# A change to a kernel

A Trainium2 kernel in raw Bass. Each change is traced through the code before it is run; then its result is given, and at the end why.

## The inputs

The reference program's inputs, by name, type and shape:

~~~text
x: float32 [128, 32, 128]
itok_B_0_15: int32 [128]
itok_B_0_8: int32 [128]
L0_cond_weights: float32 [16, 128, 128]
L0_cond_b: float32 [16, 128]
L0_ffn_w_router: float32 [16, 128]
L0_ffn_gate_up_proj: float32 [16, 128, 512]
L0_ffn_down_proj: float32 [16, 256, 128]
L0_ffn_w_gate: float32 [256, 128]
L0_ffn_w_up: float32 [256, 128]
L0_ffn_w_down: float32 [128, 256]
L1_cond_W1: float32 [10, 128, 32]
L1_cond_b1: float32 [10, 32]
L1_cond_W2: float32 [10, 32, 128]
L1_cond_b2: float32 [10, 128]
L1_cond_gamma: float32 [10, 128]
L1_cond_beta: float32 [10, 128]
L1_ffn_router_w: float32 [128, 8]
L1_ffn_w1: float32 [8, 128, 512]
L1_ffn_b1: float32 [8, 512]
L1_ffn_w2: float32 [8, 512, 128]
L1_ffn_b2: float32 [8, 128]
L1_ffn_sw1: float32 [128, 512]
L1_ffn_sb1: float32 [512]
L1_ffn_sw2: float32 [512, 128]
L1_ffn_sb2: float32 [128]
~~~

## The kernel

This version passes the check below. Parts that the changes do not touch are left out, as marked.

~~~python
import concourse.bass as bass
from concourse import mybir
from contextlib import ExitStack
def adaln_moe_two_layers(
    nc: bass.Bass,
    x: bass.AP,
    subj: bass.AP,
    lang: bass.AP,
    c0_w: bass.AP,
    c0_b: bass.AP,
    f0_router: bass.AP,
    f0_gate_up: bass.AP,
    f0_down: bass.AP,
    f0_sh_gate: bass.AP,
    f0_sh_up: bass.AP,
    f0_sh_down: bass.AP,
    c1_w1: bass.AP,
    c1_b1: bass.AP,
    c1_w2: bass.AP,
    c1_b2: bass.AP,
    c1_gamma: bass.AP,
    c1_beta: bass.AP,
# ... lines 23 to 32 left out
):
# ... lines 34 to 37 left out
    ALU = mybir.AluOpType
    ACT = mybir.ActivationFunctionType
    AX = mybir.AxisListType
    ds = bass.ds
    P = 128
    T, H = x.shape
    B = subj.shape[1]
    S = T // B
    NSUB = c0_w.shape[0]
    E0, _, F0x2 = f0_gate_up.shape
    F0 = F0x2 // 2
    C0 = F0 // P
    NLANG = c1_b2.shape[0]
    A = c1_w1.shape[1] // NLANG
    E1, _, F1 = f1_w1.shape
    C1 = F1 // P
    TOP_K = 2
    CAP = min(max(4, -(-TOP_K * 5 * T // (4 * E1))), T)
    SHARED_SCALE = 0.1
    LN_EPS = 1e-5
    BIG = 2.0 ** 120
    TINY = 1.1920929e-07
    FLOOR = -87.0
    NT = T // P
    G = 4
    NG = NT // G
    GB = G * P // S
    GP = G * P
    QB = P // S
    NLATE = 2
    NBLK = NT + E0 - 1
    NBLKP = -(-NBLK // 4) * 4
    U = 2
    UP = U * P
    GPE = CAP // UP
    NSF = 2
    NQ = E1 * GPE
    ROW = H + 2
    FAR = 65536
    DROP = 16384
    HID = NLANG * A
    NCH = -(-HID // P)
    TAIL = HID - (NCH - 1) * P
    LASTK = TAIL + NLANG
    KROWS = [P] * (NCH - 1) + [LASTK]
    assert CAP % UP == 0 and TAIL % 32 == 0 and NG % 2 == 0 and E1 % 2 == 0 and GPE % 2 == 1
    rows0 = nc.dram_tensor("rows0", (NBLKP * P, ROW), fp32).ap()
    back0 = nc.dram_tensor("back0", (T, H), fp32).ap()
    rows1 = nc.dram_tensor("rows1", (E1 * CAP, ROW), fp32).ap()
    back1 = nc.dram_tensor("back1", (TOP_K * T, H), fp32).ap()
    back1b = nc.dram_tensor("back1b", (T, H), fp32).ap()
# ... lines 89 to 96 left out
    with ctx:
        def sb(name, shape, dt=fp32):
            return ctx.enter_context(nc.sbuf_tensor(name, shape, dt))
        def sem(name):
            return ctx.enter_context(nc.semaphore(name))
        acc = sb("acc", [P, NT, H])
        featT = sb("featT", [P, T])
        disp = sb("disp", [P, NT, ROW])
        with ExitStack() as layer0:
            def sb0(name, shape, dt=fp32):
                return layer0.enter_context(nc.sbuf_tensor(name, shape, dt))
# ... lines 108 to 110 left out
            with nc.sbuf_tensor("w_raw", [P, E0 * F0x2], fp32) as w_raw:
# ... lines 112 to 127 left out
        NX = GPE
        grp_x = [sb(f"grp_x{k}", [P, U, ROW]) for k in range(NX)]
        grp_y = [sb(f"grp_y{k}", [P, U, H]) for k in range(NX)]
        xh = [sb(f"xh{k}", [P, GP], fp32r) for k in range(2)]
        xl = [sb(f"xl{k}", [P, GP], fp32r) for k in range(2)]
        used = (2 * NG + 4 + 2) * GP + 10 * F1 + 2 * NX * ROW + 2 * NX * H + 4 * GP + 2 * NCH * P
        sb("spare", [P, NSUB * H + E0 * (C0 * H + 2 * F0x2) - used])
        shg = sb("shg", [P, F0])
        shu = sb("shu", [P, F0])
        shd = sb("shd", [P, C0, H])
        rt0 = sb("rt0", [P, E0])
        rt1 = sb("rt1", [P, E1])
        c0bs = sb("c0bs", [NSUB, H])
        gam = sb("gam", [NLANG, H])
        bet = sb("bet", [NLANG, H])
        a_w1 = sb("a_w1", [P, NCH * P])
        a_w2 = sb("a_w2", [P, NCH, H])
        a_b1 = sb("a_b1", [P, NCH])
        sw1 = sb("sw1", [P, F1])
        sw2 = sb("sw2", [P, C1, H])
        sb1 = sb("sb1", [P, C1])
# ... lines 149 to 157 left out
        blk_y = [act0[:, s * H:(s + 1) * H] for s in range(4)]
        blk_i = [sb(f"blk_i{s}", [P, 1], i32) for s in range(8)]
        blk_xh = [sb(f"blk_xh{k}", [P, P], fp32r) for k in range(2)]
        blk_xl = [sb(f"blk_xl{k}", [P, P], fp32r) for k in range(2)]
        blk_s = [act0[:, 4 * H + k * F0:4 * H + (k + 1) * F0] for k in range(2)]
        blk_a = [act1[:, k * F0:(k + 1) * F0] for k in range(2)]
        blk_aT = [act1[:, (2 + k) * F0:(3 + k) * F0] for k in range(2)]
        grp_i = [sb(f"grp_i{k}", [P, U], i32) for k in range(2 * NX)]
        zrow = sb("zrow", [P, 1032])
        ident = sb("ident", [P, P])
        tri = sb("tri", [P, P], bf16)
        ones_b = sb("ones_b", [P, P], bf16)
        codes = sb("codes", [P, NT])
        subjI = sb("subjI", [NSUB, B], i32)
        langI = sb("langI", [NLANG, B], i32)
        w0off = sb("w0off", [1, B], i32)
        rowI = sb("rowI", [P, 1], i32)
        rowF = sb("rowF", [P, 1])
        colL = sb("colL", [NLANG, NCH * P])
# ... lines 177 to 183 left out
        RT = NT // 4
        assert RT % G == 0
        W = NT * E0
        assert W == NT * TOP_K * E1 and W == 512
        lg = sb("lg", [P, W])
        t1 = sb("t1", [P, W])
        t2 = sb("t2", [P, W])
# ... lines 191 to 194 left out
        before = sb("before", [P, E1], bf16)
        keep = sb("keep", [P, W])
        NR = NT // RT
        KQ = E0 * RT
# ... lines 199 to 229 left out
        PS = [ctx.enter_context(nc.psum_tensor(f"PS{i}", [P, 512], fp32)) for i in range(8)]
# ... lines 231 to 295 left out
        b_var = sem("b_var")
        b_std = sem("b_std")
        b_nb = sem("b_nb")
        b_nm = sem("b_nm")
        b_nt = sem("b_nt")
        b_xn = sem("b_xn")
        b_lg = sem("b_lg")
        b_lc = sem("b_lc")
        b_rk = sem("b_rk")
        b_bt = sem("b_bt")
        b_tk = sem("b_tk")
        ex_in = sem("ex_in")
        ex_out = sem("ex_out")
        mk1 = sem("mk1")
        pe_rank1 = sem("pe_rank1")
        slots1 = sem("slots1")
        codes0 = sem("codes0")
        codes1 = sem("codes1")
        sc1 = [[sem(f"sc1_{k}{h}") for h in range(2)] for k in range(2)]
# ... lines 315 to 342 left out
        mm = nc.tensor.matmul
        def flat(a):
            return a.rearrange("p i h -> p (i h)")
        def at(ap, i):
            return ap[i] if isinstance(i, int) else ap[ds(i, 1)].squeeze(0)
        def residual(ops, eng, n):
            eng.wait_ge(y0_ld[n % 4], 16 * (n // 4 + 1))
            a = acc[:, n * G:(n + 1) * G, :]
            ops.tensor_tensor(a, a, y0g[n % 4][:, :, :], ALU.add).then_inc(x1_done, 1)
        round_tiles = [RT] * (NT // RT - 3) + [G] * (3 * RT // G)
        first_tiles = [sum(round_tiles[:r]) for r in range(len(round_tiles))]
        NR1 = len(round_tiles)
        last_groups = [(i0 + n) // G - 1 for i0, n in zip(first_tiles, round_tiles)]
        assert RT == 2 * G and NG == 8
        def round_of(a, r):
            i0 = first_tiles[r]
            quarter = a[:, i0 // RT * RT * E1:(i0 // RT + 1) * RT * E1].rearrange("p (e i) -> p e i", i=RT)
            return quarter[:, :, i0 % RT:i0 % RT + round_tiles[r]]
        def split_rounds(n):
            return range(max(n - 3, 0) * (E0 // 2) // (NG - 2), max(n - 2, 0) * (E0 // 2) // (NG - 2))
        def tile(buf, i):
            return buf[:, i * P:(i + 1) * P]
        @block.sync
        def _(sp):
# ... lines 367 to 371 left out
            for dst, src in ((c0bs[:, :], c0_b), (gam[:, :], c1_gamma), (bet[:, :], c1_beta),
                             (rt0[:, :], f0_router), (rt1[:, :], f1_router)):
                sp.dma_start(dst, src).then_inc(ld_tab, 16)
            for g in range(2, NG):
# ... lines 376 to 408 left out
            def load_block(j, s, first=False):
                if not first:
                    sp.wait_ge(e_ac, j - 3)
                sp.dma_start(blk_x[s][:, :], at(rows0_b, j)).then_inc(bx_ld[s], 16)
# ... lines 413 to 428 left out
            def load_weights(e, k, split=None):
                if split is not None:
                    sp.wait_ge(w_sp, split)
                sp.dma_start(w1r[k][:, :], at(f1_w1, e)).then_inc(w_ld[k], 16)
            def load_rest(e, k, free_at=None):
                if free_at is not None:
                    sp.wait_ge(q_oc, free_at)
                sp.dma_start(w2r[k][:, :, :], at(f1_w2, e).rearrange("(c p) h -> p c h", p=P)).then_inc(wb_ld[k], 16)
                sp.dma_start(b1r[k][:, :], at(f1_b1, e)).then_inc(wb_ld[k], 16)
                sp.dma_start(b2r[k][:, :], f1_b2[ds(e, 1), :].partition_broadcast(P)).then_inc(wb_ld[k], 16)
            def load_group(m, k, first=False):
                if not first:
                    sp.wait_ge(q_xt, m - (NX - 1))
                    sp.wait_ge(q_ix, m - (NX - 1))
                sp.dma_start(grp_x[k][:, :, :], at(rows1_q, m)).then_inc(gx_ld[k], 16)
# ... lines 444 to 480 left out
        def _(pool):
            gp = nc.gpsimd
            gp.memset(ident[:, :], 0.0).then_inc(poolk, 1)
            pool.wait_ge(poolk, 1)
            gp.affine_select(out=ident[:, :], in_=ident[:, :], compare_op=ALU.not_equal, fill=1.0,
# ... lines 486 to 509 left out
            pool.wait_ge(poolk, 18)
            gp.tensor_copy(disp[:, :, H:H + 1], codes[:, :].unsqueeze(2)).then_inc(codes0, 1)
            pool.wait_ge(zero0, 16 * (NBLKP // 4))
            pool.wait_ge(codes0, 1)
# ... lines 514 to 536 left out
            HT = NT // 2
            for k in range(TOP_K):
                for t in range(NT):
                    if k == 0 and t in first_tiles:
                        r = first_tiles.index(t)
                        pool.wait_ge(slots1, r + 1)
                        pool.wait_ge(b_tk, (t + round_tiles[r]) // G)
                    if k == 1 and t == 0:
                        pool.wait_ge(slots1, NR1 + 1)
# ... lines 546 to 551 left out
            def scatter(q, v, back, last):
                k = v % NX
                pool.wait_ge(q_oc, q + 1)
                pool.sem_inc(pool_turn)
                for u in range(U):
                    gp.indirect_dma_start(back, bass.IndirectOffsetOnAxis(ap=grp_i[v % (2 * NX)][:, u:u + 1], axis=0),
                                          grp_y[k][:, u, :], None, bounds_check=last,
                                          oob_is_err=False).then_inc(gy_st[k], 16)
# ... lines 560 to 563 left out
            for q in range(NQ - 2 * GPE, NQ):
                if q < NQ - GPE:
                    scatter(q, q, back1, last_row)
                else:
                    scatter(q, q, back1b, last_token)
            for k in range(NX):
                pool.wait_ge(gy_st[k], 16 * U * (NQ // NX))
        @block.scalar
        def _(eng):
            sc = nc.scalar
            def cp(dst, src):
                return sc.activation(dst, src, ACT.Copy)
            eng.dma_start(c0w[:, :].rearrange("p (s h) -> p s h", s=NSUB),
                          c0_w.rearrange("s p h -> p s h")).then_inc(ld_c0w, 16)
            eng.preload_act_table(ACT.Sigmoid)
            def copy_x(n):
                eng.wait_ge(pe_xt, n + 1)
                cp(xT[n % 2][:, :], PS[0][:, :]).then_inc(xT_done, 1)
            def sigmoid(r):
                eng.wait_ge(mx0, r + 1)
                sc.activation(disp[:, r * RT:(r + 1) * RT, H + 1], m1[:, r * RT:(r + 1) * RT],
                              ACT.Sigmoid).then_inc(scored, 1)
            copy_x(0)
            for n in range(NG + 1):
                if n < NG:
# ... lines 589 to 592 left out
                    for b in range(QB):
                        eng.wait_ge(pe_c, QB * n + b + 1)
                        cp(condS[b * S:(b + 1) * S, :, :],
                           PS[1 + b][0:S, :].rearrange("p (i h) -> p i h", h=H)).then_inc(condA, 1)
                if n >= 1:
                    eng.wait_ge(pe_tok, n)
                    cp(disp[:, (n - 1) * G:n * G, 0:H],
                       PS[7][:, :].rearrange("p (i h) -> p i h", h=H)).then_inc(tok_done, 1)
                    for r in split_rounds(n):
                        eng.wait_ge(g_ld[r], 16)
                        for e in (2 * r, 2 * r + 1):
                            cp(w_guh[:, e * F0x2:(e + 1) * F0x2],
                               w_raw[:, e * F0x2:(e + 1) * F0x2]).then_inc(g_hi, 1)
            sigmoid(NR - 1)
            eng.preload_act_table(ACT.Silu)
            def shared0_silu(n):
                for c in range(C0):
                    eng.wait_ge(pe_gu, 2 * C0 * n + 2 * c + 1)
                    if n >= 1:
                        eng.wait_ge(act_done, C0 * (n - 1) + c + 1)
                    sc.activation(sil[:, c, :], PS[2 * c][:, :], ACT.Silu).then_inc(sil_done, 1)
            for n in range(NG - NLATE):
                shared0_silu(n)
            def copy_xT(j, k):
                eng.wait_ge(e_xt, j + 1)
                cp(blk_xh[k][:, :], PS[5 + k][:, 0:P]).then_inc(e_xc, 1)
            def silu(j, k, s):
                eng.wait_ge(e_gu, j + 1)
                sc.activation(blk_s[k][:, :], PS[k][:, 0:F0], ACT.Silu,
                              scale=blk_x[s][:, H + 1:H + 2]).then_inc(e_sl, 1)
            def copy_aT(j, k):
                eng.wait_ge(e_ta, j + 1)
                cp(blk_aT[k][:, :], PS[2 + k][:, 0:F0]).then_inc(e_at, 1)
            def act_stage(j, k, s, first=False, last=False):
                if not last:
                    copy_xT(j + 1, 1 - k)
                silu(j, k, s)
                if not first:
                    copy_aT(j - 1, 1 - k)
# ... lines 632 to 638 left out
                act_stage(j, j % 2, j % 4, last=j == NBLKP - 1)
            copy_aT(NBLKP - 1, (NBLKP - 1) % 2)
            for n in range(NG - NLATE, NG):
                shared0_silu(n)
            eng.wait_ge(ld_l1, 16 * (2 * (NCH - 1) + 8))
            def copy_x1(n):
                eng.wait_ge(b_xt, n + 1)
                cp(xh[n % 2][:, :], PS[0][:, :]).then_inc(b_xc, 1)
            def copy_rows(m):
                eng.wait_ge(b_bt, m + 1)
                cp(disp[:, m * G:(m + 1) * G, 0:H],
                   PS[6][:, :].rearrange("p (i h) -> p i h", h=H)).then_inc(b_tk, 1)
            def shared1_silu(n):
                for c in range(C1):
                    eng.wait_ge(s_gu, C1 * n + c + 1)
                    eng.wait_ge(b_w2, NG)
                    if n >= 2:
                        eng.wait_ge(s_dn, n - 1)
                    sc.activation(act[n % 2][:, c, :], PS[c][:, :], ACT.Silu,
                                  bias=sb1[:, c:c + 1]).then_inc(s_sl, 1)
            def split_high(n):
                eng.wait_ge(b_xn, n + 1)
                eng.wait_ge(b_w1, NCH * min(NG - 1 + n, NG))
                if n >= 2:
                    eng.wait_ge(s_gu, C1 * (n - 1))
                cp(xh[n % 2][:, :], featT[:, n * GP:(n + 1) * GP]).then_inc(s_hi, 1)
            copy_x1(0)
            for n in range(NG + 2):
# ... lines 667 to 674 left out
                            eng.wait_ge(b_w2, n - 1)
                        sc.activation(act[n % 2][0:KROWS[c], c, :], PS[1 + c][0:KROWS[c], :], ACT.Relu,
                                      bias=a_b1[0:KROWS[c], c:c + 1]).then_inc(b_rl, 1)
                if 1 <= n < NG + 1:
                    k = (n - 1) % 2
                    eng.wait_ge(b_var, n)
                    sc.activation(rstd[k][:, :], mv[:, :, 1], ACT.Sqrt, bias=epsc[:, :]).then_inc(b_std, 1)
                if n == NG + 1:
                    shared1_silu(0)
                if 3 <= n:
                    copy_rows(n - 3)
                if 1 <= n < NG + 1:
                    eng.wait_ge(b_nb, n)
                    for i in range(G):
                        ins = sc.activation(nrm[k][:, i, :], nrm[k][:, i, :], ACT.Identity,
                                            scale=rstd[k][:, i:i + 1], bias=nmr[k][:, i:i + 1])
                    ins.then_inc(b_nm, 1)
                if n == NG:
                    eng.preload_act_table(ACT.Silu)
            copy_rows(NG - 1)
            split_high(1)
            split_high(2)
            for n in range(1, NG):
                shared1_silu(n)
                if n + 2 < NG:
                    split_high(n + 2)
                if n == 2:
# ... lines 702 to 704 left out
            def q_copy(q, k):
                eng.wait_ge(q_xt, q + 1)
                cp(xh[k][:, 0:UP], PS[0][:, 0:UP]).then_inc(q_xc, 1)
            def q_silu(q, k, e, biases=None):
                if biases is not None:
                    eng.wait_ge(wb_ld[e], biases)
                for c in range(C1):
                    if c % 2 == 0:
                        eng.wait_ge(q_gu, q * (C1 // 2) + (c // 2 + 1))
                    sc.activation(act[k][:, c, 0:UP], PS[1 + k * (C1 // 2) + c // 2][:, (c % 2) * UP:(c % 2 + 1) * UP],
                                  ACT.Silu, bias=b1r[e][:, c:c + 1]).then_inc(q_sl, 1)
            def q_stage(q, b, it48=0, last=False):
                if not last:
                    q_copy(q + 1, (b + 1) % 2)
                q_silu(q, b % 2, b // GPE % 2,
                       it48 + (b // (2 * GPE) + 1) * 48 if b % GPE == 0 else None)
            q_copy(0, 0)
            q_stage(0, 0)
# ... lines 723 to 725 left out
            def scale_second(g):
                eng.wait_ge(fy_ld[g], 16 * TOP_K)
                for i in range(G):
                    ins = sc.activation(back[1][g][:, i, :], back[1][g][:, i, :], ACT.Copy,
                                        scale=wk[:, 1, g * G + i:g * G + i + 1])
                ins.then_inc(f_sc, 1)
            def scale_first(g):
                for i in range(G):
                    ins = sc.activation(back[0][g][:, i, :], back[0][g][:, i, :], ACT.Copy,
                                        scale=wk[:, 0, g * G + i:g * G + i + 1])
                ins.then_inc(f_sc, 1)
# ... lines 737 to 751 left out
        def _(dve):
            v = nc.vector
            chain = [0]
            def link(ins):
                chain[0] += 1
                ins.then_inc(dch, 1)
                dve.wait_ge(dch, chain[0])
            def bc(ap, shape):
                return ap.to_broadcast(shape)
# ... lines 761 to 778 left out
            v.engine_nop().then_inc(dve_ready, 1)
            def first_max(vals, ne, keys, out, i0, n):
                shape = [P, n, ne]
                w3 = lambda a: a[:, i0 * ne:(i0 + n) * ne].rearrange("p (i e) -> p i e", e=ne)
                top, best = m1[:, i0:i0 + n], m3[:, i0:i0 + n]
                link(v.tensor_reduce(top, w3(vals), AX.X, ALU.max))
                link(v.tensor_tensor(w3(keys), w3(vals), bc(top.unsqueeze(2), shape), ALU.is_equal))
                link(v.tensor_tensor(w3(keys), w3(keys), bc(revE[:, E0 - ne:E0].unsqueeze(1), shape), ALU.mult))
                link(v.tensor_reduce(best, w3(keys), AX.X, ALU.max))
                link(v.tensor_tensor(out.rearrange("p i e -> p e i"), w3(keys).rearrange("p i e -> p e i"),
                                     bc(best.unsqueeze(1), [P, ne, n]), ALU.is_equal))
# ... lines 790 to 792 left out
            def own(a, r):
                return et(a[:, r * KQ:(r + 1) * KQ], RT)
            def first_expert(r):
                first_max(lg, E0, t1, own(mask, r).rearrange("p e i -> p i e"), r * RT, RT)
                v.engine_nop().then_inc(mx0, 1)
                both = slice(r * KQ, (r + 1) * KQ)
                link(v.tensor_tensor_scan(seen[:, both], rst1[:, :], mask[:, both], 0.0, ALU.mult, ALU.add))
                v.engine_nop().then_inc(mk0, 1)
            over = [P, E0, RT]
            def read_rank(r):
                dve.wait_ge(pe_rank0, r + 1)
                total, later = (page[0], page[7])[r % 2], (page[7], page[0])[r % 2]
                link(v.tensor_tensor(later, total, PS[6][:, 3 * P:3 * P + E0], ALU.add))
                link(v.tensor_tensor(et(rank, RT), et(PS[6][:, 2 * P:3 * P], RT), bc(total.unsqueeze(2), over), ALU.add))
                v.engine_nop().then_inc(rk0, 1)
# ... lines 808 to 838 left out
            for n in range(NG + 1):
# ... lines 840 to 856 left out
                if n >= 1:
                    dve.wait_ge(pe_l, n)
                    v.tensor_copy(lg[:, m * G * E0:n * G * E0], PS[6][:, 0:G * E0]).then_inc(lg_done, 1)
                    if n * G % RT == 0:
                        dve.wait_ge(lg_done, n)
                        first_expert(n * G // RT - 1)
            def glu0(n):
                for c in range(C0):
                    dve.wait_ge(sil_done, C0 * n + c + 1)
                    dve.wait_ge(pe_gu, 2 * C0 * n + 2 * c + 2)
                    if n >= 2:
                        dve.wait_ge(pe_dn, n - 1)
                    v.tensor_tensor(act[n % 2][:, c, :], PS[2 * c + 1][:, :], sil[:, c, :],
                                    ALU.mult).then_inc(act_done, 1)
            def add0(n):
                dve.wait_ge(pe_dn, n + 1)
                a = acc[:, n * G:(n + 1) * G, :]
                v.tensor_tensor(a, a, PS[4][:, :].rearrange("p (i h) -> p i h", h=H), ALU.add).then_inc(acc0, 1)
# ... lines 875 to 880 left out
            def low_half(e):
                cols = slice(e * F0x2, (e + 1) * F0x2)
                dve.wait_ge(g_hi, e + 1)
                v.tensor_tensor(w_gul[:, cols], w_raw[:, cols], w_guh[:, cols].bitcast(fp32),
                                ALU.subtract).then_inc(g_lo, 1)
# ... lines 886 to 896 left out
            def index(c, turn):
                dve.wait_ge(bx_ld[c % 4], turn * 32 + (c // 4 + 1) * 16)
                v.tensor_scalar(blk_i[c][:, :], blk_x[c % 4][:, H:H + 1], -1.0, float(FAR), ALU.mult,
                                ALU.add).then_inc(e_ix, 1)
            def low(j, k):
                dve.wait_ge(e_xc, j + 1)
                v.tensor_tensor(blk_xl[k][:, :], PS[5 + k][:, 0:P], blk_xh[k][:, :].bitcast(fp32),
                                ALU.subtract).then_inc(e_xl, 1)
            def glu(j, k, s):
                dve.wait_ge(e_sl, j + 1)
                v.scalar_tensor_tensor(out=blk_a[k][:, :], in0=PS[k][:, F0:F0x2], scalar=blk_x[s][:, H + 1:H + 2],
                                       in1=blk_s[k][:, :], op0=ALU.mult, op1=ALU.mult).then_inc(e_ac, 1)
            def result(j, s, stored=None):
                dve.wait_ge(e_dn, j + 1)
                if stored is not None:
                    dve.wait_ge(by_st[s], stored)
                v.tensor_copy(blk_y[s][:, :], PS[4 if s % 2 == 0 else 7][:, 0:H]).then_inc(e_oc, 1)
            def dve_stage(j, c, turn=0, stored=None):
                if not (isinstance(j, int) and j + 1 == NBLKP):
                    low(j + 1, (c + 1) % 2)
                index(c, turn)
                glu(j, c % 2, c % 4)
                if not (isinstance(j, int) and j < 2):
                    result(j - 2, (c - 2) % 4, stored)
            low(0, 0)
            for j in range(8):
                dve_stage(j, j, stored=16 if j >= 6 else None)
            with dve.Fori(0, NBLKP // 8 - 2) as it:
                for c in range(8):
# ... lines 926 to 939 left out
            WE = NT * E1
            L3 = [P, NT, E1]
            def first_choices(r):
                i0 = first_tiles[r]
                cols = slice(i0 // RT * RT * E1, (i0 // RT + 1) * RT * E1)
                first_max(lg, E1, t2, round_of(mask, r).rearrange("p e i -> p i e"), i0, round_tiles[r])
                link(v.tensor_tensor_scan(seen[:, cols], rst1[:, 0:E1 * RT], mask[:, cols], 0.0, ALU.mult, ALU.add))
                v.engine_nop().then_inc(mk1, 1)
            def first_slots(r):
                i0, n = first_tiles[r], round_tiles[r]
                dve.wait_ge(pe_rank1, r + 1)
                last = round_of(seen, r)[:, :, n - 1]
                if r == 0:
                    link(v.tensor_copy(before[:, :], last))
                elif (i0 + n) % RT == 0:
                    link(v.tensor_tensor(before[:, :], before[:, :], last, ALU.add))
                pos = et(PS[4][:, 0:n * E1] if i0 + n == NT - G else PS[7][:, WE:WE + n * E1], n)
                link(v.scalar_tensor_tensor(out=round_of(keep, r), in0=pos, scalar=float(CAP), in1=round_of(mask, r),
                                            op0=ALU.is_lt, op1=ALU.mult))
                link(v.tensor_tensor(round_of(t3, r), pos, bc(baseE[:, :].unsqueeze(2), [P, E1, n]), ALU.add))
                v.engine_nop().then_inc(b_rk, 1)
                link(v.tensor_tensor(round_of(t3, r), round_of(t3, r), round_of(keep, r), ALU.mult))
                link(v.tensor_reduce(slotF[:, 0, i0:i0 + n], round_of(t3, r).rearrange("p e i -> p i e"), AX.X, ALU.add))
                v.tensor_scalar(slot[:, 0, i0:i0 + n], slotF[:, 0, i0:i0 + n], float(DROP), None,
                                ALU.add).then_inc(slots1, 1)
            def x1_low(n):
                dve.wait_ge(b_xc, n + 1)
                if n >= 2:
                    dve.wait_ge(b_w1, NCH * (n - 1))
                v.tensor_tensor(xl[n % 2][:, :], PS[0][:, :], xh[n % 2][:, :].bitcast(fp32),
                                ALU.subtract).then_inc(b_xl, 1)
            def second_codes(h):
                half = slice(h * (NT // 2), (h + 1) * (NT // 2))
                dve.wait_ge(sc1[0][h], 16 * (NT // 2))
                v.tensor_scalar(disp[:, half, H:H + 1], codes[:, half].unsqueeze(2), float(-T), None,
                                ALU.add).then_inc(codes1, 1)
            def split_features(n):
                dve.wait_ge(b_w1, NCH * min(NG - 1 + n, NG))
                if n >= 2:
                    dve.wait_ge(s_gu, C1 * (n - 1))
                f = featT[:, n * GP:(n + 1) * GP]
                dve.wait_ge(s_hi, n + 1)
                v.tensor_tensor(xl[n % 2][:, :], f, xh[n % 2][:, :].bitcast(fp32), ALU.subtract).then_inc(s_sp, 1)
# ... lines 983 to 988 left out
            add0(NG - 2)
            for n in range(NG + 3):
                if n == NG:
                    split_features(0)
                if n + 1 < NG:
                    x1_low(n + 1)
                if n == 0:
                    add0(NG - 1)
                if n - 4 in last_groups[:-2]:
                    first_slots(last_groups.index(n - 4))
                if 1 <= n < NG + 1:
                    m = n - 1
                    k = m % 2
                    dve.wait_ge(b_w2, n)
                    dve.wait_ge(x1_done, n)
                    if m >= 2:
                        dve.wait_ge(b_nt, m - 1)
                    link(v.tensor_tensor(nrm[k][:, :, :], PS[4][:, :].rearrange("p (i h) -> p i h", h=H),
                                         acc[:, m * G:(m + 1) * G, :], ALU.add))
# ... lines 1008 to 1013 left out
                if 2 <= n < NG + 2:
                    g = n - 2
                    dve.wait_ge(b_nt, g + 1)
                    f3 = featT[:, g * GP:(g + 1) * GP].rearrange("p (b s) -> p b s", s=S)
                    link(v.tensor_tensor(f3, PS[5][:, :].rearrange("p (b s) -> p b s", s=S),
                                         bc(gamT[:, g * GB:(g + 1) * GB].unsqueeze(2), [P, GB, S]), ALU.mult))
# ... lines 1020 to 1022 left out
                    dve.wait_ge(b_std, n)
                    link(v.reciprocal(rstd[k][:, :], rstd[k][:, :]))
                    v.scalar_tensor_tensor(out=nmr[k][:, :], in0=mv[:, :, 0], scalar=-1.0, in1=rstd[k][:, :],
                                           op0=ALU.mult, op1=ALU.mult).then_inc(b_nb, 1)
                if n == NG + 2:
                    first_slots(NR1 - 2)
                if n >= 3:
                    m = n - 3
                    dve.wait_ge(b_lg, m + 1)
                    v.tensor_copy(lg[:, m * G * E1:(m + 1) * G * E1], PS[7][:, 0:G * E1]).then_inc(b_lc, 1)
                    if (m + 1) * G in first_tiles[1:] + [NT]:
                        dve.wait_ge(b_lc, m + 1)
                        first_choices((first_tiles[1:] + [NT]).index((m + 1) * G))
            def add1(n):
                dve.wait_ge(s_dn, n + 1)
                a = acc[:, n * G:(n + 1) * G, :]
                link(v.scalar_tensor_tensor(out=a, in0=PS[4][:, :].rearrange("p (i h) -> p i h", h=H),
                                            scalar=SHARED_SCALE, in1=a, op0=ALU.mult, op1=ALU.add))
                v.tensor_tensor(a, a, bc(sb2[:, :].unsqueeze(1), [P, G, H]), ALU.add).then_inc(s_ac, 1)
# ... lines 1042 to 1044 left out
            rie = lambda a: a.rearrange("p (r i e) -> p r i e", e=E1, i=RT)
            link(v.tensor_tensor(te(t1[:, 0:WE], E1), te(lg[:, 0:WE], E1), bc(m1[:, :].unsqueeze(2), L3), ALU.subtract))
            link(v.tensor_scalar(rie(t2[:, 0:WE]), parts(mask[:, 0:WE]), FLOOR, None, ALU.mult))
            link(v.scalar_tensor_tensor(out=t2[:, 0:WE], in0=t1[:, 0:WE], scalar=FLOOR, in1=t2[:, 0:WE],
# ... lines 1049 to 1066 left out
            split_features(2)
            link(v.tensor_reduce(m1[:, :], te(lg[:, 0:WE], E1), AX.X, ALU.max))
            v.tensor_tensor(te(t1[:, 0:WE], E1), te(lg[:, 0:WE], E1), bc(m1[:, :].unsqueeze(2), L3),
                            ALU.subtract).then_inc(ex_in, 1)
            for n in range(2):
# ... lines 1072 to 1075 left out
            dve.wait_ge(ex_out, 1)
            link(v.tensor_reduce(m1[:, :], te(t1[:, 0:WE], E1), AX.X, ALU.add))
            link(v.reciprocal(m1[:, :], m1[:, :]))
            link(v.tensor_tensor(te(lg[:, 0:WE], E1), te(t1[:, 0:WE], E1), bc(m1[:, :].unsqueeze(2), L3), ALU.mult))
            add1(2)
            split_features(5)
            link(v.tensor_tensor(rie(t2[:, 0:WE]), parts(keep[:, 0:WE]), rie(lg[:, 0:WE]), ALU.mult))
            link(v.tensor_tensor(te(t2[:, WE:2 * WE], E1), by_t(keep[:, WE:2 * WE], NT), te(lg[:, 0:WE], E1), ALU.mult))
            link(v.tensor_reduce(wk[:, :, :], t2[:, :].rearrange("p (k i e) -> p k i e", k=TOP_K, e=E1), AX.X, ALU.add))
            link(v.tensor_tensor(m1[:, :], wk[:, 0, :], wk[:, 1, :], ALU.add))
            link(v.tensor_scalar(m1[:, :], m1[:, :], TINY, None, ALU.max))
            link(v.reciprocal(m1[:, :], m1[:, :]))
            link(v.tensor_tensor(wk[:, :, :], wk[:, :, :], bc(m1[:, :].unsqueeze(1), [P, TOP_K, NT]), ALU.mult))
            of_last = lambda k: te(t2[:, k * WE:(k + 1) * WE], E1)[:, :, E1 - 1]
            link(v.tensor_tensor(wkB[:, :], of_last(0), of_last(1), ALU.add))
            link(v.tensor_tensor(wkB[:, :], wkB[:, :], m1[:, :], ALU.mult))
# ... lines 1092 to 1095 left out
            def q_index(k, i, turn):
                dve.wait_ge(gx_ld[k], turn * 16 + 16)
                v.tensor_scalar(grp_i[i][:, :], grp_x[k][:, :, H], -1.0, float(FAR), ALU.mult,
                                ALU.add).then_inc(q_ix, 1)
            def q_token(q, k, i, turn):
                dve.wait_ge(q_ix, q)
                dve.wait_ge(gx_ld[k], turn * 16 + 16)
                link(v.tensor_scalar(tokF[:, :], grp_x[k][:, :, H], -1.0, float(FAR), ALU.mult, ALU.add))
                link(v.tensor_scalar(tokK[:, :], tokF[:, :], float(T), float(-T), ALU.is_ge, ALU.mult))
                v.tensor_tensor(grp_i[i][:, :], tokF[:, :], tokK[:, :], ALU.add).then_inc(q_ix, 1)
            def q_low(q, k):
                dve.wait_ge(q_xc, q + 1)
                v.tensor_tensor(xl[k][:, 0:UP], PS[0][:, 0:UP], xh[k][:, 0:UP].bitcast(fp32),
                                ALU.subtract).then_inc(q_xl, 1)
            def split_weights(k, loaded, e2):
                dve.wait_ge(w_ld[k], loaded)
                v.tensor_copy(w1h[k][:, :], w1r[k][:, :]).then_inc(w_sp, 1)
                dve.wait_ge(w_sp, e2 + 1)
                v.tensor_tensor(w1l[k][:, :], w1r[k][:, :], w1h[k][:, :].bitcast(fp32), ALU.subtract).then_inc(w_sp, 1)
            def q_result(q, k, y, e, turn=None):
                dve.wait_ge(q_dn, q + 1)
                if turn is not None:
                    dve.wait_ge(gy_st[y], turn * (16 * U))
                v.tensor_tensor(grp_y[y][:, :, :], PS[5 + k][:, 0:UP].rearrange("p (u h) -> p u h", h=H),
                                bc(b2r[e][:, :].unsqueeze(1), [P, U, H]), ALU.add).then_inc(q_oc, 1)
            def q_stage(q, b, it2=0, it4=0, it16=0):
                if not (isinstance(q, int) and q + 2 >= NQ):
                    if isinstance(q, int) and q + 2 >= NQ - GPE:
                        q_token(q + 2, (b + 2) % NX, (b + 2) % (2 * NX), it2 + (b + 2) // NX)
                    else:
                        q_index((b + 2) % NX, (b + 2) % (2 * NX), it2 + (b + 2) // NX)
                    q_low(q + 2, b % 2)
                q_result(q, b % 2, b % NX, b // GPE % 2, it2 + b // NX if b >= NX else None)
                if b % (2 * GPE) == 1:
                    split_weights(1, it16 + 16 * (b // (2 * GPE) + 1), it4 + (b // (2 * GPE) * 4 + 2))
                if b % (2 * GPE) == GPE + 1 and not (isinstance(q, int) and q + GPE >= NQ):
                    split_weights(0, it16 + 16 * (b // (2 * GPE) + 2), it4 + (b // (2 * GPE) * 4 + 4))
# ... lines 1133 to 1143 left out
            def add_first(g):
                dve.wait_ge(fy_ld[g], 16 * TOP_K)
                for i in range(G):
                    t = g * G + i
                    ins = v.scalar_tensor_tensor(out=acc[:, t, :], in0=back[0][g][:, i, :], scalar=wk[:, 0, t:t + 1],
                                                 in1=acc[:, t, :], op0=ALU.mult, op1=ALU.add)
                ins.then_inc(f_k0, 1)
            def group(g):
                return acc[:, g * G:(g + 1) * G, :]
# ... lines 1153 to 1182 left out
        def _(pe):
            def tr(dst, src, k=P):
                return nc.tensor.transpose(dst, src, ident[0:k, 0:k])
            def x_in(n):
                pe.wait_ge(x_ld[n], 16)
                if n >= 1:
                    pe.wait_ge(xT_done, n)
                for i in range(G):
                    last = tr(tile(PS[0], i), acc[:, n * G + i, :])
                last.then_inc(pe_xt, 1)
            def keep_busy(bank, n):
                for _ in range(n):
                    mm(bank[:, :], ident[:, :], zrow[:, 0:512], start=True, stop=True)
            def rank0(r):
                both = slice(r * KQ, (r + 1) * KQ)
                if r == 0:
                    pe.wait_ge(poolk, 18)
                pe.wait_ge(mk0, r + 1)
                pe.wait_ge(lg_done, min(2 * r + 2, NG))
                mm(PS[6][:, 2 * P:3 * P], tri[:, :], mask[:, both], start=True, stop=False)
                mm(PS[6][:, 2 * P:3 * P], ones_b[:, :], seen[:, both], start=False, stop=True)
                mm(PS[6][:, 3 * P:3 * P + E0], ones_b[:, :],
                   seen[:, both].rearrange("p (e i) -> p e i", i=RT)[:, :, RT - 1],
                   start=True, stop=True).then_inc(pe_rank0, 1)
            def subject_offsets(n):
                _, offs = nc.values_load_multi_w_load_instructions(
                    w0off[0:1, n * GB:(n + 1) * GB], engines=(mybir.EngineType.PE,), min_val=0,
                    max_val=(NSUB - 1) * H, skip_runtime_bounds_check_because="subjects are under NSUB")
                return offs
# ... lines 1212 to 1266 left out
            def shared0_up(n):
                for c in range(C0):
                    for w, b in ((shg, 2 * c), (shu, 2 * c + 1)):
                        if n >= 1:
                            pe.wait_ge(act_done, C0 * (n - 1) + c + 1)
                        mm(PS[b][:, :], w[:, c * P:(c + 1) * P], featT[:, n * GP:(n + 1) * GP],
                           start=True, stop=True).then_inc(pe_gu, 1)
            def shared0_down(n):
                pe.wait_ge(act_done, C0 * (n + 1))
                if n >= 1:
                    pe.wait_ge(acc0, n)
                for i in range(G):
                    for c in range(C0):
                        last = mm(tile(PS[4], i), tile(act[n % 2][:, c, :], i), shd[:, c, :],
                                  start=c == 0, stop=c == C0 - 1)
                last.then_inc(pe_dn, 1)
# ... lines 1283 to 1285 left out
            for n in range(1, NG - NLATE):
                shared0_up(n)
                if n == 2:
                    pe.wait_ge(bx_rows, 1)
                    pe.wait_ge(rk0, NR)
                    mm(PS[6][0:1, 0:NBLKP], bexpF[:, :], ident[:, 0:NBLKP], start=True, stop=True).then_inc(pe_bx, 1)
                shared0_down(n - 1)
            shared0_down(NG - NLATE - 1)
            def x_tr(j, s, turn, k):
                pe.wait_ge(bx_ld[s], turn * 16 + 16)
                tr(PS[5 + k][:, 0:P], blk_x[s][:, 0:H]).then_inc(e_xt, 1)
            def gate_up(j, k, off):
                pe.wait_ge(e_xl, j + 1)
                high, low = (w[:, ds(off, F0x2)] for w in (w_guh, w_gul))
                mm(PS[k][:, :], blk_xh[k][:, :], high, start=True, stop=False)
                mm(PS[k][:, :], blk_xh[k][:, :], low, start=False, stop=False)
                mm(PS[k][:, :], blk_xl[k][:, :], high, start=False, stop=True).then_inc(e_gu, 1)
            def a_tr(j, k):
                pe.wait_ge(e_ac, j + 1)
                for c in range(C0):
                    last = tr(tile(PS[2 + k], c), tile(blk_a[k], c))
                last.then_inc(e_ta, 1)
            def down(j, k, off, first=False):
                pe.wait_ge(e_at, j + 1)
                if not first:
                    pe.wait_ge(e_oc, j - 1)
                for c in range(C0):
                    last = mm(PS[4 if k == 0 else 7][:, 0:H], blk_aT[k][:, c * P:(c + 1) * P],
                              w_dn[:, ds(off + c * H, H)], start=c == 0, stop=c == C0 - 1)
                last.then_inc(e_dn, 1)
            def offsets(j, n):
                _, vals = nc.values_load_multi_w_load_instructions(
                    w_at[0:1, ds(j, n), :].rearrange("o j k -> o (j k)"), engines=(mybir.EngineType.PE,), min_val=0,
                    max_val=(E0 - 1) * max(F0x2, C0 * H),
                    skip_runtime_bounds_check_because="a count of at most E0 - 1, times the stride")
                return vals[0::2], [nc.s_assert_within(
                    v, 0, (E0 - 1) * C0 * H, skip_runtime_bounds_check_because="the down weights' stride")
                    for v in vals[1::2]]
# ... lines 1324 to 1352 left out
            def x1_in(n):
                pe.wait_ge(x1_done, n + 1)
                if n >= 1:
                    pe.wait_ge(b_xl, n)
                for i in range(G):
                    last = tr(tile(PS[0], i), acc[:, n * G + i, :])
                last.then_inc(b_xt, 1)
            WE = NT * E1
            def rank1(r):
                i0, n = first_tiles[r], round_tiles[r]
                half = i0 + n == NT - G
                pos = PS[4][:, 0:n * E1] if half else PS[7][:, WE:WE + n * E1]
                pos = pos.rearrange("p (e i) -> p e i", i=n)
                pe.wait_ge(mk1, r + 1)
                if not half:
                    pe.wait_ge(b_lc, (i0 + n) // G)
                mm(pos, tri[:, :], round_of(mask, r), start=True, stop=False)
                last = mm(pos, ones_b[:, :], round_of(seen, r), start=False, stop=r == 0)
                if r:
                    last = mm(pos, ones_b[:, :], before[:, :].unsqueeze(2).to_broadcast([P, E1, n]),
                              start=False, stop=True)
                last.then_inc(pe_rank1, 1)
            def shared1_up(n, k, chunks=range(C1)):
                pe.wait_ge(s_sp, n + 1)
                for c in chunks:
                    if not (isinstance(n, int) and n == 0):
                        pe.wait_ge(s_sl, n * C1 - C1 + (c + 1))
                    high, low = sw1h[:, c * P:(c + 1) * P], sw1l[:, c * P:(c + 1) * P]
                    mm(PS[c][:, :], high, xh[k][:, :], start=True, stop=False)
                    mm(PS[c][:, :], high, xl[k][:, :], start=False, stop=False)
                    mm(PS[c][:, :], low, xh[k][:, :], start=False, stop=True).then_inc(s_gu, 1)
# ... lines 1384 to 1391 left out
            for n in range(NG + 3):
# ... lines 1393 to 1416 left out
                if 1 <= n < NG + 1:
# ... lines 1418 to 1423 left out
                    for i in range(G):
                        if i == 2 and n - 4 in last_groups[:-2]:
                            rank1(last_groups.index(n - 4))
                        for c in range(NCH):
                            last = mm(tile(PS[4], i), tile(act[m % 2][0:KROWS[c], c, :], i),
                                      a_w2[0:KROWS[c], c, :], start=c == 0, stop=c == NCH - 1)
                    last.then_inc(b_w2, 1)
                elif n - 4 in last_groups[:-2]:
                    rank1(last_groups.index(n - 4))
                if 2 <= n < NG + 2:
# ... lines 1434 to 1436 left out
                        pe.wait_ge(b_xn, m)
                    for i in range(G):
                        last = tr(tile(PS[5], i), nrm[m % 2][:, i, :])
                    last.then_inc(b_nt, 1)
                if n >= 3:
                    m = n - 3
                    pe.wait_ge(b_xn, m + 1)
                    if m >= 1:
                        pe.wait_ge(b_lc, m)
                        if m > last_groups[0]:
                            pe.wait_ge(b_rk, sum(g < m for g in last_groups[:-2]))
                    for i in range(G):
                        last = mm(PS[7][:, i * E1:(i + 1) * E1], tile(featT, m * G + i), rt1[:, :],
                                  start=True, stop=True)
                    last.then_inc(b_lg, 1)
                    if n == NG + 2:
                        rank1(NR1 - 2)
                    if m >= 1:
                        pe.wait_ge(b_tk, m)
                    for i in range(G):
                        last = tr(tile(PS[6], i), tile(featT, m * G + i))
                    last.then_inc(b_bt, 1)
            def rank_second():
                pe.wait_ge(b_tk, NG)
                pe.wait_ge(mk1, NR1 + 1)
                mm(PS[6][:, 0:E1], ones_b[:, :], before[:, :], start=True, stop=True)
                mm(PS[5][:, 0:WE], tri[:, :], mask[:, WE:2 * WE], start=True, stop=False)
                mm(PS[5][:, 0:WE], ones_b[:, :], seen[:, WE:2 * WE], start=False, stop=True).then_inc(pe_rank1, 1)
            def shared1_down(n, k):
                pe.wait_ge(s_sl, n * C1 + C1)
                if not (isinstance(n, int) and n == 0):
                    pe.wait_ge(s_ac, n)
                for i in range(G):
                    if isinstance(n, int) and n == 0 and i == G // 2:
                        rank_second()
                    for c in range(C1):
                        last = mm(tile(PS[4], i), tile(act[k][:, c, :], i), sw2[:, c, :],
                                  start=c == 0, stop=c == C1 - 1)
                last.then_inc(s_dn, 1)
# ... lines 1476 to 1483 left out
            def q_tr(k, turn):
                pe.wait_ge(gx_ld[k], turn * 16 + 16)
                for u in range(U):
                    last = tr(tile(PS[0], u), grp_x[k][:, u, 0:H])
                last.then_inc(q_xt, 1)
            def q_up(q, k, e):
                for c in range(C1):
                    y = PS[1 + k * (C1 // 2) + c // 2][:, (c % 2) * UP:(c % 2 + 1) * UP]
                    high, low = (w[e][:, c * P:(c + 1) * P] for w in (w1h, w1l))
                    mm(y, high, xh[k][:, 0:UP], start=True, stop=False)
                    mm(y, high, xl[k][:, 0:UP], start=False, stop=False)
                    last = mm(y, low, xh[k][:, 0:UP], start=False, stop=True)
                    if c % 2 == 1:
                        last.then_inc(q_gu, 1)
            def q_down(q, k, e, first=False):
                pe.wait_ge(q_sl, q * C1 + C1)
                if not first:
                    pe.wait_ge(q_oc, q - 1)
                for u in range(U):
                    for c in range(C1):
                        last = mm(PS[5 + k][:, u * P:(u + 1) * P], act[k][:, c, u * P:(u + 1) * P],
                                  w2r[e][:, c, :], start=c == 0, stop=c == C1 - 1)
                last.then_inc(q_dn, 1)
            def q_stage(q, w, e, we, k, turn, weights=None, first=False, last=False):
                pe.wait_ge(q_xl, q + 1)
                if not last:
                    q_tr(k, turn)
                if weights is not None:
                    pe.wait_ge(w_sp, weights)
                q_up(q, w, e)
                if not (isinstance(q, int) and q == 0):
                    q_down(q - 1, 1 - w, we, first=first)
            def q_args(b, it2=0, it4=0):
                return (b % 2, b // GPE % 2, (b - 1) // GPE % 2, (b + 1) % NX, it2 + (b + 1) // NX,
                        it4 + 2 * (b // GPE + 1) if b % GPE == 0 else None)
            pe.wait_ge(s_sl, C1 * (NG - 1) + 1)
            q_tr(0, 0)
# ... lines 1521 to 1531 left out
def kernel(**inputs):
# ... lines 1533 to 1572 left out
    args = [nc.dram_tensor(f"in_{k}", a.shape, mybir.dt.from_np(a.dtype), kind="ExternalInput").ap()
            for k, a in arrays.items()]
    res = nc.dram_tensor("out_x", (nb * ns, h), mybir.dt.float32, kind="ExternalOutput").ap()
# ... lines 1576 to 1579 left out
~~~

## The check

Each version is built for the chip and then run in the instruction-level simulator with its race detector on. The run must end, and the outputs must be finite and agree with the reference within bounds. A version can fail by a data race, a semaphore race, a deadlock, NaN or inf, wrong values, a read of memory that it has not written, or a refusal by the build. The simulator fills memory that was never written with NaN and refuses most reads of bytes that still belong to an earlier tile.

## Change 1, to the kernel above

~~~diff
--- before.py
+++ after.py
@@ -135,8 +135,8 @@
         shg = sb("shg", [P, F0])
         shu = sb("shu", [P, F0])
         shd = sb("shd", [P, C0, H])
-        rt0 = sb("rt0", [P, E0])
-        rt1 = sb("rt1", [P, E1])
+        routers = sb("routers", [P, E0 + P + E1])
+        rt0, ident, rt1 = routers[:, 0:E0], routers[:, E0:E0 + P], routers[:, E0 + P:E0 + P + E1]
         c0bs = sb("c0bs", [NSUB, H])
         gam = sb("gam", [NLANG, H])
         bet = sb("bet", [NLANG, H])
@@ -164,7 +164,6 @@
         blk_aT = [act1[:, (2 + k) * F0:(3 + k) * F0] for k in range(2)]
         grp_i = [sb(f"grp_i{k}", [P, U], i32) for k in range(2 * NX)]
         zrow = sb("zrow", [P, 1032])
-        ident = sb("ident", [P, P])
         tri = sb("tri", [P, P], bf16)
         ones_b = sb("ones_b", [P, P], bf16)
         codes = sb("codes", [P, NT])
@@ -302,7 +301,6 @@
         b_lg = sem("b_lg")
         b_lc = sem("b_lc")
         b_rk = sem("b_rk")
-        b_bt = sem("b_bt")
         b_tk = sem("b_tk")
         ex_in = sem("ex_in")
         ex_out = sem("ex_out")
@@ -352,6 +350,7 @@
         round_tiles = [RT] * (NT // RT - 3) + [G] * (3 * RT // G)
         first_tiles = [sum(round_tiles[:r]) for r in range(len(round_tiles))]
         NR1 = len(round_tiles)
+        LAST4 = NT * E1 + RT * E1
         last_groups = [(i0 + n) // G - 1 for i0, n in zip(first_tiles, round_tiles)]
         assert RT == 2 * G and NG == 8
         def round_of(a, r):
@@ -645,9 +644,10 @@
                 eng.wait_ge(b_xt, n + 1)
                 cp(xh[n % 2][:, :], PS[0][:, :]).then_inc(b_xc, 1)
             def copy_rows(m):
-                eng.wait_ge(b_bt, m + 1)
-                cp(disp[:, m * G:(m + 1) * G, 0:H],
-                   PS[6][:, :].rearrange("p (i h) -> p i h", h=H)).then_inc(b_tk, 1)
+                eng.wait_ge(b_lg, m + 1)
+                cp(disp[:, m * G:(m + 1) * G - 1, 0:H],
+                   PS[6][:, 0:(G - 1) * (P + E1)].rearrange("p (i w) -> p i w", w=P + E1)[:, :, 0:P])
+                cp(disp[:, (m + 1) * G - 1, 0:H], PS[7][:, LAST4:LAST4 + P]).then_inc(b_tk, 1)
             def shared1_silu(n):
                 for c in range(C1):
                     eng.wait_ge(s_gu, C1 * n + c + 1)
@@ -1029,7 +1029,10 @@
                 if n >= 3:
                     m = n - 3
                     dve.wait_ge(b_lg, m + 1)
-                    v.tensor_copy(lg[:, m * G * E1:(m + 1) * G * E1], PS[7][:, 0:G * E1]).then_inc(b_lc, 1)
+                    v.tensor_copy(te(lg[:, m * G * E1:((m + 1) * G - 1) * E1], E1),
+                                  te(PS[6][:, 0:(G - 1) * (P + E1)], P + E1)[:, :, P:P + E1])
+                    v.tensor_copy(lg[:, ((m + 1) * G - 1) * E1:(m + 1) * G * E1],
+                                  PS[7][:, LAST4 + P:LAST4 + P + E1]).then_inc(b_lc, 1)
                     if (m + 1) * G in first_tiles[1:] + [NT]:
                         dve.wait_ge(b_lc, m + 1)
                         first_choices((first_tiles[1:] + [NT]).index((m + 1) * G))
@@ -1443,19 +1446,15 @@
                     pe.wait_ge(b_xn, m + 1)
                     if m >= 1:
                         pe.wait_ge(b_lc, m)
+                        pe.wait_ge(b_tk, m)
                         if m > last_groups[0]:
                             pe.wait_ge(b_rk, sum(g < m for g in last_groups[:-2]))
                     for i in range(G):
-                        last = mm(PS[7][:, i * E1:(i + 1) * E1], tile(featT, m * G + i), rt1[:, :],
-                                  start=True, stop=True)
+                        out = PS[6][:, i * (P + E1):(i + 1) * (P + E1)] if i < G - 1 else PS[7][:, LAST4:LAST4 + P + E1]
+                        last = mm(out, tile(featT, m * G + i), routers[:, E0:E0 + P + E1], start=True, stop=True)
                     last.then_inc(b_lg, 1)
                     if n == NG + 2:
                         rank1(NR1 - 2)
-                    if m >= 1:
-                        pe.wait_ge(b_tk, m)
-                    for i in range(G):
-                        last = tr(tile(PS[6], i), tile(featT, m * G + i))
-                    last.then_inc(b_bt, 1)
             def rank_second():
                 pe.wait_ge(b_tk, NG)
                 pe.wait_ge(mk1, NR1 + 1)
~~~

### Trace

1. Hunks, in order.
 - `routers` [P, E0+P+E1] replaces `rt0`, `rt1` and `ident`, which become slices of it. The old `ident` goes.
 - Semaphore `b_bt` goes. `LAST4 = NT*E1 + RT*E1` is added.
 - ACT `copy_rows(m)` waits `b_lg` and reads PS[6] (three tiles) and PS[7] (the fourth), with two copies and one increment of `b_tk`.
 - DVE reads logits from PS[6] and PS[7], with two copies and one `b_lc`.
 - PE moves its `b_tk` wait before the logits, writes four 136-column products and drops the four transposes with `b_bt`.

2. Numbers. `W == 512 == NT*E0 == NT*TOP_K*E1` and `RT == 2*G`, with RT = NT//4 and G = 4, give RT = 8, NT = 32, E0 = 16, E1 = 8. PS[6] viewed with h=H and G tiles gives H = 128. So P+E1 = 136, three tiles take columns 0:408 of PS[6], and LAST4 = 256+64 = 320, so the fourth takes 320:456 of PS[7]. All are inside one 512-column bank. The ranks use PS[7][:, 256:256+n*8], at most 256:320. Columns do not overlap, so no value is overwritten through the shared columns.

3. Is the product right? `mm(out, tile(featT, ..), routers[:, 16:152])` gives featT.T @ [ident | rt1]. Columns 0:128 are the transposed rows and 128:136 the logits. `copy_rows` takes `[:, :, 0:P]` and PS[7][320:448]; DVE takes 128:136 and PS[7][448:456]. These agree. The `start=True` of one tile clears bits of its bank, but every product is a single complete group, so no open sum is harmed. Rank groups in PS[7] open and close in consecutive PE instructions in `rank1`, so they are not split either.

4. Who writes `routers`? The DMA writes `rt0[:, :]` and `rt1[:, :]`, and Pool writes `ident[:, :]` by memset and affine_select. These are disjoint column ranges under the same names. Layer 0 transposes already use `ident` long before layer 1. The size is unchanged at 16+128+8 columns.

5. Removed block. The only printed wait on `b_bt` was in `copy_rows`, now `b_lg`. One `b_lg` per m is attached to the fourth product, and matmuls complete in program order, so all four tiles are ready. `b_tk` and `b_lc` each still rise once per m; ACT and DVE are strict FIFO, so the second copy's increment follows the first copy.

6. Does the earlier `b_tk` wait deadlock? For m=1 PE waits `b_tk >= 1`, from `copy_rows(0)` on `b_lg >= 1`, which is already raised. For m=7 (n=10), `b_tk >= 7` needs `copy_rows(6)` at ACT n=9, behind `shared1_silu(0)`. The old code had the same wait at the end of n=10, with only the `b_rk` wait, the logits and `rank1(5)` between. Thus any shared-up product that ACT needs had to be issued before both positions. No cycle here.

7. PE reuse of both banks for logits. At m≥1 PE waits `b_lc(m)` and `b_tk(m)`, so both readers of the preceding products are done. PE then waits `b_rk` for earlier rank reads. This pair is closed.

8. Is the other PS[7] writer, `rank1`, also held off ACT? The rounds are [8,4,4,4,4,4,4], first_tiles [0,8,12,16,20,24,28], last_groups [1..7]. At PE n=5, `rank1(0)` runs at i==2 of the `b_w2` block. It waits `mk1 >= 1` and `b_lc >= 2`, then writes PS[7][:, 256:320]. The most recent logits were m=1, with `b_lg = 2`, in PE n=4. ACT `copy_rows(1)` reads PS[7][:, 320:448] after `b_lg >= 2` and raises `b_tk` to 2. `rank1` has no `b_tk` wait, and PE's next one, `b_tk >= 2`, comes later in n=5 with m=2.

9. Could an indirect chain order it? `mk1` and `b_lc` come from DVE. DVE n=4 waits `b_std(4)`, which ACT n=4 raises before `copy_rows(1)`, and `b_nt(3)`, which depends on normalisation from ACT n=3. ACT's `b_nm(4)` follows `copy_rows(1)`, but the transposes that use it come after the `b_w2` block in PE n=5. The ReLU of group 4 is placed in ACT n=4 ahead of `copy_rows(1)`. The detailed waits in 667 to 674, 1393 to 1416 and 1418 to 1423 are left out; the printed ones give no order. Middle trip n=7: `rank1(2)` waits `b_lc >= 4` against `copy_rows(3)`, the same gap. At n=9, `rank1(4)` faces `copy_rows(5)`. `rank1(5)` uses PS[4], so it escapes. The last round's call is not printed.

10. Disjoint columns do not help: the Trainium skill's PSUM page says that a TensorE write and a ScalarE read of one bank and quadrant at once collide at any address. The old `pe.wait_ge(b_lc, ...)` before `rank1` guarded just that for DVE, when DVE was the only reader of PS[7].

11. The two readers. On `b_lg(m+1)` ACT starts on PS[6][:, 0:408] while DVE starts on the same bank, released by the same increment; afterwards both read PS[7]. Neither waits for the other in the printed code. The same skill page counts ScalarE read with VectorE read as a collision too. Before the change ACT read PS[6] and DVE read PS[7], so this is new from m=0. `first_slots` reading PS[7] next to `copy_rows` is a further pair.

12. Operand legality: fp32 PSUM reads, one PSUM input each, and an output of 136 fp32 columns, all legal. The helper `te` is not printed; its uses elsewhere fit a [P, t, E] view.

13. Weighing. Values, sizes and progress look sound. Two bank pairs lack order: ACT with DVE on PS[6]/PS[7] from the first group, and the `rank1` write against ACT's PS[7] read from n=5. Whether the detector counts two reads is uncertain; the write against a read is the firmer case, though the DVE chain before `mk1` makes actual overlap in time unlikely. A bank conflict reported as a data race is the forecast.

Verdict before the run: it fails with a data race (chance of passing: 21 in 100).

### Result

The version failed with a data race.

~~~text
PsumBankConflict: PSUM bank conflict (core 0): DVE READ(PS6) and the earlier Activation READ(PS6) both use PSUM bank 6, partitions 0-31, and nothing orders them: the earlier instruction is Activation instruction #258 and engine DVE is only synchronized with Activation instructions through #257.
Prior Instruction I-1319 : ACT Activation wait:S[b_lg]>=1 out=[dt.float32@disp_set:[[4160, 128], [130, 3], [1, 128]]] in=[dt.float32@PS6_set:[[512, 128], [136, 3], [1, 128]], 0, 1, 0] func=ActivationFunctionType.Copy 
Current Instruction I-2646 : DVE TensorCopy wait:S[b_lg]>=1 out=[dt.float32@lg_set:[[512, 128], [1, 24]]] in=[dt.float32@PS6_set+128:[[512, 128], [136, 3], [1, 8]]] 
~~~

## Trying a fix

Step 11 found it: Activation I-1319 reads PS6 columns 0:408 and DVE I-2646 reads the same bank, both released by b_lg>=1. DVE needs a wait on b_tk before its two copies; b_lc then also carries ACT's reads to rank1, closing step 8's PS7 gap.

~~~diff
--- before.py
+++ after.py
@@ -1030,4 +1030,5 @@
                     m = n - 3
                     dve.wait_ge(b_lg, m + 1)
+                    dve.wait_ge(b_tk, m + 1)
                     v.tensor_copy(te(lg[:, m * G * E1:((m + 1) * G - 1) * E1], E1),
                                   te(PS[6][:, 0:(G - 1) * (P + E1)], P + E1)[:, :, P:P + E1])
~~~

Both ACT copies of group m now end before DVE reads either bank, and rank1's b_lc wait orders its PS7 write after them. first_slots raises b_rk before the next PS7 logits, so that pair holds too. The new risk is a cycle at n=9, where copy_rows(6) stands behind shared1_silu(0); its products likely need nothing from DVE after this wait. A left-out keep_busy call on bank 6 or 7 is the other risk. A pass is likely. Chance of passing: 82 in 100.

The patched version passed the check.

The pass confirms that the added order clears the reported pair and closes no cycle; the pass says nothing of a chip, as the patched version was not run on one. It cures the fault and keeps the merged products, but gives up ACT and DVE reading at once. "PS6 columns 0:408" is the view; the Activation read takes the first 128 of each 136 columns and ends at column 400, while the DVE read ends at 408. "DVE needs a wait" names one side; ACT could wait on `b_lc` instead, given a further wait on `b_tk` in `rank1`; `first_slots` follows `rank1` through `pe_rank1`. The forecast guessed at left-out lines for the cycle and `keep_busy`.

## Why change 1 failed

The rule is in the Trainium skill's PSUM page: two engines on one bank and quadrant need an order, reads against reads included. Before the change the banks kept them apart: ACT read PS[6] after `b_bt`, and DVE read its logits from PS[7].

On a chip, that page measured ScalarE and VectorE reads of one bank and quadrant at disjoint columns, when they overlap, raising `PSUM_COLLISION` and mostly returning wrong data. This kernel was not run on one.

The trace in hindsight. The forecast was right, and step 11 decided it with the reported pair at m=0.

The result settles the doubt in step 13 about whether two reads count: they do for this detector, and this pair came first, ahead of the `rank1` write that step 13 called firmer. The failing run stopped before the `rank1` pair of steps 8 to 10 and the `first_slots` pair of step 11, so as failures they are not run. In the patched version `b_lc` rises only after `b_tk`, which orders `rank1` behind ACT's PS[7] reads. `first_slots` follows `pe_rank1` and so those reads too, and `b_rk` holds back the next logits. For the last round, whose calls are left out, this is likely. Step 9 leaned in part on left-out lines and said so; step 12 took the shape of `te` from its uses.

To carry over. When a change merges two results into one matmul output or one PSUM bank, list every engine that reads or writes that bank and, for each two accesses by different engines that share a quadrant, look for an order, by one wait or by a chain of waits, reader against reader included. Disjoint columns and a shared producer semaphore do not order them.
